# A change to a kernel

A Trainium2 kernel in raw Bass. Each change is traced through the code before it is run; then its result is given, and at the end why.

## The inputs

The reference program's inputs, by name, type and shape:

~~~text
x: float32 [8, 256, 64, 64]
L0_conv_w_qkv: float32 [768, 256, 1, 1]
L0_conv_w_dw: float32 [768, 1, 5, 5]
L0_conv_w_pw: float32 [768, 8, 1, 1]
L0_conv_w_proj: float32 [256, 512, 1, 1]
L0_conv_bn_gamma: float32 [256]
L0_conv_bn_beta: float32 [256]
L0_conv_bn_mean: float32 [256]
L0_conv_bn_var: float32 [256]
L0_ffn_gate_w: float32 [256, 8]
L0_ffn_gate_b: float32 [8]
L0_ffn_w1: float32 [8, 256, 1024]
L0_ffn_b1: float32 [8, 1024]
L0_ffn_w2: float32 [8, 1024, 256]
L0_ffn_b2: float32 [8, 256]
~~~

## The kernel

This version passes the check below. Parts that the changes do not touch are left out, as marked.

~~~python
import concourse.bass as bass
from concourse import mybir
from contextlib import ExitStack
B, CH, HW = 8, 256, 64
NTOK = HW * HW
KC = CH // 128
TILE = 512
NT = NTOK // TILE
BLK = 4
POS = BLK * BLK
NB = HW // BLK
GRID = NB + 1
GG = GRID * GRID
NGRID = POS * GG
NTRT = -(-NGRID // 128)
NTR = -(-NTRT // 4)
NCHUNK = 6
NG = 16
CHUNKS = [("k", 0), ("v", 0), ("k", 1), ("v", 1), ("q", 0), ("q", 1)]
FIRST_Q = 4
NPAIR = NG // 2
AHEAD = 4
HALVES = ((0, 0), (0, 1), (1, 0))
NE, CAP, FF = 8, 5120, 1024
FT = FF // 128
NSLOT = NE * CAP
TOKENS = B * NTOK
QUADS = TOKENS // TILE
NSB = CAP // TILE
# ... lines 30 to 36 stand in the diff
class Ring:
    def __init__(self, size, keys):
        self.size, self.at = size, {k: (n % size, n // size) for n, k in enumerate(keys)}
        assert len(keys) % size == 0
        self.per = len(keys) // size
    def __getitem__(self, key):
        return self.at[key]
def nothing(*_):
    pass
def hold(eng, sem, value):
    eng.wait_ge(sem, value)
    eng.nop(nofuse=True)
# ... lines 49 to 105 left out
def psum_rings():
    main, turn = [], []
    layer_norm(dict(mu=lambda u: main.append(("mu", u)), norm=lambda u: main.append(("norm", u)),
                    var=nothing, root=nothing, recip=nothing))
    image(dict(ln=nothing, recip=nothing, prep=nothing, out=nothing, vka=nothing,
               qkv=lambda t: main.extend(("qkv", t, w) for w in range(NT)),
               tr=lambda t: turn.extend(("tr", t, m) for m in range(NTR)),
# ... lines 113 to 124 stand in the diff
    ALU, ACT, AX = mybir.AluOpType, mybir.ActivationFunctionType, mybir.AxisListType
    G, T = psum_rings()
    with ExitStack() as ctx:
        def sb(name, shape, dt=f32):
            return ctx.enter_context(nc.sbuf_tensor(name, shape, dt))
        def under(*specs):
            with ExitStack() as shared:
                return [shared.enter_context(nc.sbuf_tensor(*spec)) for spec in specs]
        def sem(name):
            return ctx.enter_context(nc.semaphore(name))
        xt = [sb(f"xt{i}", [128, KC, TILE]) for i in range(2)]
        xn = sb("xn", [128, KC, NTOK])
# ... lines 137 to 161 stand in the diff
        bnr = sb("bnr", [128, 4, CH])
        gate = sb("gate", [128, KC, NE])
        gate_b = sb("gate_b", [128, NE])
        carry = sb("carry", [128, NE])
        small = sb("small", [128, 2, 4, 24])
        stat = sb("stat", [128, 2, 4, 16])
        sidx = sb("sidx", [128, 4, 4], u32)
        con = sb("con", [128, NCON])
# ... lines 170 to 175 stand in the diff
        std = [kt[0:8, i * 256:(i + 1) * 256] for i in range(2)]
# ... lines 177 to 182 stand in the diff
        sq = [cif[:, 2048 + i * 1024:3072 + i * 1024].rearrange("p (k n) -> p k n", k=KC) for i in range(2)]
# ... lines 184 to 190 stand in the diff
        Kb = ctx.enter_context(nc.psum_tensor("K0", [128, 512], f32))
        Sb = [Kb, Vb[0]]
        g_full = [sem(f"g_full{i}") for i in range(3)]
        g_out = [sem(f"g_out{i}") for i in range(3)]
        t_full = [sem(f"t_full{i}") for i in range(2)]
        t_out = [sem(f"t_out{i}") for i in range(2)]
# ... lines 197 to 202 stand in the diff
        begin_at_1 = [*g_out, *t_out, *v_out]
        prime = sb("prime", [128, 10, NE])
        xt_in = [sem(f"xt_in{i}") for i in range(2)]
        sq_done = sem("sq_done")
        ss_done, root_done, inv_done = sem("ss_done"), sem("root_done"), sem("inv_done")
        ci_in = [sem(f"ci_in{g}") for g in range(NG)]
        dwt_in = [sem(f"dwt_in{i}") for i in range(2)]
        toep_done = sem("toep_done")
        toep_high, toep_split = sem("toep_high"), sem("toep_split")
# ... lines 212 to 223 left out
        def full(eng, b, key):
            bank, n = G[key]
            eng.wait_ge(g_full[bank], b * G.per + n + 1)
            return Gb[bank], g_out[bank]
        def tfull(eng, b, key):
            bank, n = T[key]
            eng.wait_ge(t_full[bank], b * T.per + n + 1)
            return Tb[bank], t_out[bank]
        def emptied(eng, b, key):
            bank, n = G[key]
            hold(eng, g_out[bank], b * G.per + n + 2)
# ... lines 235 to 240 stand in the diff
            return xn[:, :, :].rearrange("p k (s n) -> p k s n", s=POS)[:, :, :, 32 * u:32 * u + 32]
        def grid_view(w):
            qy, pair = w // 2, w % 2
# ... lines 244 to 247 left out
        @block.sync
        def _(sp):
            loads = [(con[:, :], D["con"]), (wq[:, :, :, :], D["wq"]), (wp[:, :, :], D["wp"]), (pwt[:, :, :, :], D["pw"]),
# ... lines 251 to 257 stand in the diff
            for i, first in enumerate([*qe_out, *y1_out]):
                sp.dma_start(prime[:, i, :], D["gate_b"].to_broadcast([128, NE])).then_inc(first, 16)
            with sp.Fori(0, B) as b:
# ... lines 261 to 268 left out
                def load_dwt(t_):
                    if t_ < 2:
                        hold(sp, toep_done, b * 96 + 1)
# ... lines 272 to 291 stand in the diff
                                     qe[:, g % 4, :]).then_inc(qe_out[g % 4], 16)
                load_x(("ln", 0))
                load_x(("ln", 1))
                load_dwt(0)
# ... lines 296 to 314 stand in the diff
                    emptied(sp, b, ("proj", u, 0))
                    emptied(sp, b, ("proj", u, 1))
                    sp.dma_start(D["y1"][bass.ds(b * NTOK + u * TILE, TILE), :].rearrange("(j p) d -> p j d", p=128),
# ... lines 318 to 323 left out
        def _(pool):
            for first in [*begin_at_1, k_out, toep_done, carried]:
                pool.sem_inc(first, 1)
            for i, first in enumerate(sc_out):
# ... lines 328 to 334 stand in the diff
            nc.gpsimd.memset(eps[:, 0:1], 1e-6).then_inc(setup, 1)
            nc.gpsimd.memset(eps[:, 1:2], 1e-5).then_inc(setup, 1)
            nc.gpsimd.memset(eps[:, 2:3], 1e-15).then_inc(setup, 1)
            hold(pool, w_in, W_IN)
            hold(pool, zfill, 16 * (NSLOT // 512))
# ... lines 340 to 350 stand in the diff
                for u in range(NT):
                    hold(pool, sidx_done, b * 8 + u + 1)
                    for j in range(4):
                        nc.gpsimd.indirect_dma_start(
                            out=D["slots"], out_offset=bass.IndirectOffsetOnAxis(ap=sidx[:, u % 4, j:j + 1], axis=0),
                            in_=tn[u % 4][:, j, :], in_offset=None,
                            bounds_check=NSLOT - 1, oob_is_err=False).then_inc(sc_out[u % 4], 16)
# ... lines 358 to 360 left out
        def _(pe):
            def bank(b, key):
                i, n = G[key]
                pe.wait_ge(g_out[i], b * G.per + n + 1)
                return Gb[i], g_full[i]
            def tbank(b, key):
                i, n = T[key]
                pe.wait_ge(t_out[i], b * T.per + n + 1)
                return Tb[i], t_full[i]
            mm = nc.tensor.matmul
            pe.sem_inc(conv_done, 16)
            pe.wait_ge(w_in, W_IN)
            pe.wait_ge(setup, 8 + 4)
            with pe.Fori(0, B) as b:
                def mu(u):
# ... lines 376 to 378 left out
                    for k in range(KC):
                        last = mm(o[:, :], mean_w[:, :], xt[s][:, k, :], start=k == 0, stop=k == 1)
                    last.then_inc(done, 1)
                def var(u):
# ... lines 383 to 385 left out
                    for h in range(2):
                        at = 7 - (2 * (u % 4) + h)
                        for k in range(KC):
                            last = mm(Sb[u // 4][0:8, 0:256], c_["row7"][:, at:at + 8], sq[u % 2][:, k, 256 * h:256 * h + 256],
                                      start=u % 4 + h + k == 0, stop=u % 4 + h + k == 5)
                    last.then_inc(ss_done, 1)
                def norm(u):
# ... lines 393 to 395 left out
                    for h in range(2):
                        r = 2 * (u % 4) + h
                        last = mm(o[:, 256 * h:256 * h + 256], ident[0:8, r:r + 1].to_broadcast([8, 128]), std[u // 4],
# ... lines 399 to 404 left out
                def qkv(t_):
# ... lines 406 to 408 left out
                    for w in range(NT):
                        o, done = bank(b, ("qkv", t_, w))
                        for k in range(KC):
                            last = mm(o[:, :], wq[:, k, t_, :], xn[:, k, w * TILE:(w + 1) * TILE],
                                      start=k == 0, stop=k == 1)
                        last.then_inc(done, 1)
                def tr(t_):
                    kind, h = CHUNKS[t_]
                    grid_ready(pe, b, t_)
                    def own_vk(m4):
                        i, n = T[("tr", t_, m4)]
                        pe.wait_ge(t_out[i], b * T.per + n + 2)
                        for j, m, n_ in tiles_of(m4):
                            last = mm(Kb[:, 0:129], ktn[0:n_, m, :], vt[0:n_, m4 % 2, j, :], start=m == 0, stop=m == NTRT - 1)
                        if m4 == NTR - 1:
                            last.then_inc(k_full, 1)
# ... lines 425 to 427 left out
                    for m4 in range(NTR):
                        o, done = tbank(b, ("tr", t_, m4))
                        for j, m, n_ in tiles_of(m4):
                            last = nc.tensor.transpose(o[0:n_, 128 * j:128 * j + 128], flat[:, 128 * m:128 * m + n_], ident)
                        last.then_inc(done, 1)
# ... lines 433 to 436 left out
                def conv(t_, half):
                    for g in range(8 * half, 8 * half + 8):
                        n = NG * t_ + g
                        i = (n // 2) % 2
                        if g % 2 == 0:
                            pe.wait_ge(in_split, b * 48 + n // 2 + 1)
                            pe.wait_ge(toep_split, b * 48 + n // 2 + 1)
                            pe.wait_ge(v_out[i], b * 24 + n // 4 + 1)
                        o = Vb[i]
                        at = 256 * (g % 2)
# ... lines 447 to 455 stand in the diff
                            turn_conv(t_, g // 2 - 1)
                def turn_conv(t_, p):
                    n = NG * t_ + 2 * p
                    pe.wait_ge(v_out[(n // 2) % 2], b * 24 + n // 4 + 2)
                    o, done = tbank(b, ("ct", t_, p))
                    for i in range(4):
                        last = nc.tensor.transpose(o[:, 128 * i:128 * i + 128],
                                                   qe[:, (2 * p + i // 2) % 4, 128 * (i % 2):128 * (i % 2) + 128], ident)
                    last.then_inc(done, 1)
                def vka(h):
                    pe.wait_ge(k_out, b * 4 + 2 * h + 2)
                    for p in (6, 7):
                        i, n = T[("ct", 2 * h + 1, p)]
                        pe.wait_ge(t_out[i], b * T.per + n + 2)
                    for m in range(32):
                        hf, s = m // POS, m % POS
                        last = mm(Kb[:, 0:129], kta[:, hf, s, :], vta[:, hf, s, :], start=m == 0, stop=m == 31)
                    last.then_inc(k_full, 1)
                def out():
                    for i in range(4):
                        pe.wait_ge(qe_out[i], b * 128 + 128 + 16)
                    pe.wait_ge(k_out, b * 4 + 5)
# ... lines 478 to 487 stand in the diff
                        mm(o[:, :], vk[:, c, :], tile_of(c, s), start=True, stop=True).then_inc(done, 1)
                        if c == 0:
# ... lines 490 to 495 stand in the diff
                    pe.wait_ge(xt_in[sl], (b * XT.per + n) * 16 + 16)
                    for i in range(2):
                        o, done = bank(b, ("proj", s, i))
                        for j in range(2):
                            at = (2 * i + j) * 128
# ... lines 501 to 503 left out
                            for k in range(KC):
                                last = mm(oo[:, 128 * k:128 * k + 128], xt[sl][:, k, at:at + 128], ident,
                                          start=False, stop=k == 1)
                        last.then_inc(done, 1)
                def turn(s):
                    pe.wait_ge(tn_done, b * NT + s + 1)
                    for k in range(KC):
                        o, done = tbank(b, ("tn", s, k))
# ... lines 512 to 537 stand in the diff
        def pairs_ahead(t_, p):
            n = NPAIR * t_ + p
            last = NPAIR * (FIRST_Q if t_ < FIRST_Q else NCHUNK)
            return [n + 1] if n + 1 < last else [], [n + AHEAD] if n + AHEAD < last else []
        def conv_evacuation(eng, b, t_, half, mine, relu, copy, split):
            kind, h = CHUNKS[t_]
            for p in range(4 * half, 4 * half + 4):
# ... lines 545 to 552 left out
                eng.wait_ge(conv_done, b * 96 + n + 2 + 16)
                if kind != "q" and p >= 2:
                    j, m = T[("ct", t_, p - 2)]
                    eng.wait_ge(t_full[j], b * T.per + m + 1)
                elif kind != "q" and t_ > 0 or t_ == 4 and p < 2:
                    j, m = T[("ct", t_ - 1, 6 + p)]
                    eng.wait_ge(t_full[j], b * T.per + m + 1)
# ... lines 560 to 578 left out
        def _(act):
            A = nc.scalar.activation
            act.wait_ge(zset, 1)
            for i in range(NSLOT * CH // (128 * 1024)):
                act.dma_start(D["slots"][i * 512:(i + 1) * 512, :].rearrange("(p r) d -> p (r d)", p=128),
                              zero).then_inc(zfill, 16)
            act.wait_ge(setup, 8)
            act.wait_ge(bn_eps, 1)
            A(bnr[:, 3, :], bnr[:, 3, :], ACT.Sqrt, bias=eps[:, 1:2]).then_inc(bn_sd, 1)
            with act.Fori(0, B) as b:
                def relu(dst, src, done):
                    A(dst, src, ACT.Relu).then_inc(done, 1)
# ... lines 591 to 594 left out
                def mu(u):
# ... lines 596 to 598 left out
                    A(sq[u % 2].rearrange("p k (s n) -> p k s n", s=POS), block_rows(u), ACT.Square).then_inc(sq_done, 1)
                def root(half):
                    act.wait_ge(ss_done, b * NT + 4 * half + 4)
                    A(std[half], Sb[half][0:8, 0:256], ACT.Sqrt, bias=eps[0:8, 0:1]).then_inc(root_done, 1)
                def ln():
                    layer_norm(dict(mu=mu, var=nothing, root=root, recip=nothing, norm=nothing))
                def qkv(t_):
                    kind, h = CHUNKS[t_]
                    for w in range(0, NT, 2):
# ... lines 608 to 623 stand in the diff
                            act.wait_ge(ci_in[g + i], b * 96 + 16 * (t_ + 1))
                        A(conv_hi[t_ >= FIRST_Q][:, g:g + 2, :, :], conv_in[:, g:g + 2, :, :].bitcast(f32), ACT.Copy)\
                            .then_inc(in_high, 1)
# ... lines 627 to 632 stand in the diff
                        o, done = tfull(act, b, ("tr", t_, m4))
                        o = o[:, :].rearrange("p (j c) -> p j c", j=4)
                        n, rows = len(tiles_of(m4)), tiles_of(m4)[-1][2]
                        if CHUNKS[t_][0] == "k":
                            relu(ktn[0:rows, 4 * m4:4 * m4 + n, :], o[0:rows, 0:n, :], done)
# ... lines 638 to 647 stand in the diff
                            emptied(act, b, ("inv", s, c - 2))
                        elif s:
                            emptied(act, b, ("inv", s - 1, c + 2))
                        o, done = full(act, b, ("num", s, c))
                        A(num[c % 2], o[:, :], ACT.Copy).then_inc(done, 1)
                def proj(s):
                    act.wait_ge(var_done, b * NT + s + 1)
                    A(stat[:, s % 2, :, 8:9], stat[:, s % 2, :, 7:8], ACT.Sqrt, bias=eps[:, 1:2]).then_inc(sd_done, 1)
                def turn(s):
                    for k in range(KC):
                        o, done = tfull(act, b, ("tn", s, k))
                        A(tnt[:, k, :], o[:, :], ACT.Copy).then_inc(done, 1)
                image(dict(ln=ln, qkv=qkv, tr=tr, prep=prep, out=nothing, vka=nothing, den=dens, attend=attend, proj=proj,
                           turn=turn, logit=nothing, recip=nothing, rank=nothing, flush=lambda t_: turned(act, b, t_, 7, 0, copy),
                           conv=lambda t_, half: conv_evacuation(act, b, t_, half, 0, relu, copy, split)))
        @block.vector
        def _(dve):
# ... lines 665 to 671 left out
            dve.wait_ge(setup, 8)
# ... lines 673 to 675 left out
            link0(V.tensor_tensor(bnr[:, 0, :], bnr[:, 0, :], bnr[:, 3, :], ALU.mult))
            link0(V.tensor_tensor(bnr[:, 2, :], bnr[:, 2, :], bnr[:, 0, :], ALU.mult))
# ... lines 678 to 684 stand in the diff
                def link(ins):
                    here[0] += 1
# ... lines 687 to 694 left out
                def mu(u):
                    s, n = XT[("ln", u)]
                    dve.wait_ge(xt_in[s], (b * XT.per + n) * 16 + 16)
# ... lines 698 to 705 left out
                def inverse(half):
                    dve.wait_ge(root_done, b * 2 + half + 1)
                    V.reciprocal(std[half], std[half]).then_inc(inv_done, 1)
                def norm(u):
                    o, done = full(dve, b, ("norm", u))
                    V.tensor_tensor(block_rows(u), block_rows(u), o[:, :].rearrange("p (o s n) -> p o s n", o=1, s=POS)
                                    .to_broadcast([128, KC, POS, 2 * NB]), ALU.mult).then_inc(done, 1)
                def ln():
                    layer_norm(dict(mu=mu, var=nothing, root=nothing, recip=inverse, norm=norm))
                def qkv(t_):
                    kind, h = CHUNKS[t_]
                    for w in range(1, NT, 2):
# ... lines 718 to 725 stand in the diff
                    h, conv = c % 2, c // 2
                    dve.wait_ge(k_full, b * 4 + 2 * h + conv + 1)
# ... lines 728 to 739 stand in the diff
                        V.tensor_tensor(conv_in[:, g:g + 2, :, :], conv_in[:, g:g + 2, :, :].bitcast(f32),
                                        conv_hi[t_ >= FIRST_Q][:, g:g + 2, :, :], ALU.subtract).then_inc(in_split, 1)
                def prep(t_):
                    split([NPAIR * t_], range(NPAIR * t_, NPAIR * t_ + AHEAD))
                def tr(t_):
# ... lines 745 to 751 left out
                            copy(vt[0:rows, m4 % 2, 0:n, 0:128], o[0:rows, 0:n, :], done)
                    if CHUNKS[t_][0] == "v":
# ... lines 754 to 760 stand in the diff
                def attend(s):
                    for c in range(4):
                        o, done = full(dve, b, ("inv", s, c))
# ... lines 764 to 770 left out
                def proj(s):
                    dve.wait_ge(y1_out[s % 2], (b * 4 + s // 2) * 16 + 16)
                    for i in range(2):
                        o, done = full(dve, b, ("proj", s, i))
                        V.tensor_tensor(y1[s % 2][:, 2 * i:2 * i + 2, :], o[:, :].rearrange("p (j d) -> p j d", j=2),
                                        bias[:, :].rearrange("p (o d) -> p o d", o=1).to_broadcast([128, 2, CH]),
                                        ALU.add).then_inc(done, 1)
# ... lines 778 to 790 left out
                    for j in range(4):
                        ins = V.tensor_scalar(tn[s % 4][:, j, :], y1[s % 2][:, j, :], st[:, j, 6:7], st[:, j, 14:15],
# ... lines 793 to 806 stand in the diff
                    link(V.tensor_tensor(cand, cand, over4(c_["rev"]), ALU.mult))
                    link(V.tensor_reduce(st[:, :, 10:11], cand, AX.X, ALU.max))
# ... lines 809 to 818 stand in the diff
                                         carry[:, :].rearrange("p (o e) -> p o e", o=1).to_broadcast([128, 4, NE]), ALU.add))
                    V.tensor_tensor(carry[:, :], carry[:, :], o[:, 32:32 + NE], ALU.add).then_inc(carried, 1)
                    link(V.tensor_tensor(pos, pos, oh, ALU.mult))
# ... lines 822 to 830 left out
                    V.tensor_tensor(sidx[:, s % 4, :].rearrange("p (j o) -> p j o", o=1), st[:, :, 11:12], st[:, :, 13:14],
                                    ALU.add).then_inc(sidx_done, 1)
# ... lines 833 to 836 left out
def experts(nc, D):
# ... lines 838 to 841 left out
    with ExitStack() as ctx:
        def sb(name, shape, dt=f32):
            return ctx.enter_context(nc.sbuf_tensor(name, shape, dt))
        def sem(name):
            return ctx.enter_context(nc.semaphore(name))
# ... lines 847 to 857 left out
        ident = sb("ident2", [128, 128])
        prime = sb("prime2", [128, 2, NE])
        Rb = [ctx.enter_context(nc.psum_tensor(f"R{i}", [128, 512], f32)) for i in range(2)]
        Hb = [ctx.enter_context(nc.psum_tensor(f"H{i}", [128, 512], f32)) for i in range(4)]
        Yb = [ctx.enter_context(nc.psum_tensor(f"Y{i}", [128, 512], f32)) for i in range(2)]
# ... lines 863 to 915 left out
        def _(pe):
            mm = nc.tensor.matmul
            pe.wait_ge(id_in, 16)
            with pe.Fori(0, NE // 2) as ep:
                def turn(m):
                    pe.wait_ge(rows_in[m % 2], (ep * NSB + m // 2 + 1) * 16)
                    for k in range(KC):
                        pe.wait_ge(r_out[k], ep * PER + m + 1)
                        for j in range(4):
                            last = nc.tensor.transpose(Rb[k][:, 128 * j:128 * j + 128], rows[m % 2][:, j, 128 * k:128 * k + 128],
                                                       ident[:, :])
                        last.then_inc(r_full[k], 1)
                def first(m):
# ... lines 929 to 933 left out
                    for f in range(FT):
                        pe.wait_ge(h_out[f % 4], 2 * (ep * PER + m) + f // 4 + 1)
                        for k in range(KC):
                            for hw, hx in HALVES:
                                last = mm(Hb[f % 4][:, :], w1[par][hw][:, k, 128 * f:128 * f + 128], rowt[s][hx][:, k, :],
# ... lines 939 to 984 left out
                def split(par, layer):
                    src, dst = ((w1s, w1[par]), (w2s, w2[par]))[layer]
                    dve.wait_ge(w_in[layer], (ep * 4 + 2 * par + 2) * 16)
                    V.tensor_copy(dst[0][:, :, :], src[:, :, :]).then_inc(w_hi, 1)
                    dve.wait_ge(w_hi, ep * 4 + 2 * par + layer + 1)
                    V.tensor_tensor(dst[1][:, :, :], src[:, :, :], dst[0][:, :, :], ALU.subtract).then_inc(w_split, 1)
# ... lines 991 to 1019 left out
def combine(nc, keep, D, out):
# ... lines 1021 to 1023 left out
    with ExitStack() as ctx:
        def sb(name, shape, dt=f32):
            return ctx.enter_context(nc.sbuf_tensor(name, shape, dt))
        def sem(name):
            return ctx.enter_context(nc.semaphore(name))
# ... lines 1029 to 1039 left out
        ident = sb("ident3", [128, 128])
        prime = sb("prime3", [128, 2, NE])
        Pb = [ctx.enter_context(nc.psum_tensor(f"P{i}", [128, 512], f32)) for i in range(4)]
# ... lines 1043 to 1091 left out
        def _(pe):
            pe.wait_ge(id_in, 16)
            with pe.Fori(0, B) as b:
                for u in range(NT):
                    pe.wait_ge(z_done, b * NT + u + 1 + NS)
                    for k in range(KC):
                        i = 2 * (u % 2) + k
                        pe.wait_ge(p_out[i], b * 4 + u // 2 + 1)
                        for j in range(4):
                            last = nc.tensor.transpose(Pb[i][:, 128 * j:128 * j + 128], v[u % 2][:, j, 128 * k:128 * k + 128],
# ... lines 1102 to 1104 left out
        def _(act):
            A = nc.scalar.activation
# ... lines 1107 to 1126 left out
        def _(dve):
# ... lines 1128 to 1134 left out
            with dve.Fori(0, B) as b:
# ... lines 1136 to 1140 left out
                for u in range(NT + 1):
                    if u < NT:
# ... lines 1143 to 1152 left out
                        V.tensor_tensor(vv, ll, yy, ALU.add).then_inc(z_done, 1)
# ... lines 1154 to 1163 left out
def metaformer(nc, D, out):
    f32, u32 = mybir.dt.float32, mybir.dt.uint32
    D["slots"] = nc.dram_tensor("slots", (NSLOT, CH), f32, kind="Internal").ap()
    D["ybuf"] = nc.dram_tensor("ybuf", (NSLOT, CH), f32, kind="Internal").ap()
    D["y1"] = nc.dram_tensor("y1", (TOKENS, CH), f32, kind="Internal").ap()
    with ExitStack() as ctx:
        keep = (ctx.enter_context(nc.sbuf_tensor("dlog", [128, TOKENS // 128, NE], f32)),
                ctx.enter_context(nc.sbuf_tensor("kept", [128, TOKENS // 128], f32)),
                ctx.enter_context(nc.sbuf_tensor("gidx", [128, TOKENS // 128], u32)))
# ... lines 1173 to 1175 left out
def constants():
    import numpy as np
    con = np.zeros((128, NCON), np.float32)
# ... lines 1179 to 1196 stand in the diff
    wq = np.asarray(w_qkv).reshape(768, CH)[ch]
    wq = wq.transpose(2, 0, 1).reshape(KC, 128, NCHUNK, 128).transpose(1, 0, 2, 3)
    wp = np.asarray(w_proj).reshape(CH, 512).T.reshape(4, 128, CH).transpose(1, 0, 2)
    pad = np.zeros((768, 11, 11), np.float32)
    pad[:, 3:8, 3:8] = np.asarray(w_dw).reshape(768, 5, 5)
    py, qa, qq = np.arange(4), np.arange(2), np.arange(4)
# ... lines 1203 to 1211 left out
def kernel(**inputs):
# ... lines 1213 to 1216 left out
    arrays = lay_out(i["x"], i["L0_conv_w_qkv"], i["L0_conv_w_dw"], i["L0_conv_w_pw"], i["L0_conv_w_proj"],
                     i["L0_ffn_gate_w"], i["L0_ffn_b1"])
    for name in ("bn_gamma", "bn_beta", "bn_mean", "bn_var"):
# ... lines 1220 to 1226 stand in the diff
    out = nc.dram_tensor("out", (B, CH, NTOK), mybir.dt.float32, kind="ExternalOutput").ap()
    metaformer(nc, D, out)
    r = run_bass_kernel_spmd(nc, [arrays], core_ids=[0])
    return np.asarray(r.results[0]["out"]).reshape(B, CH, HW, HW)
~~~

## The check

Each version is built for the chip and then run in the instruction-level simulator with its race detector on. The run must end, and the outputs must be finite and agree with the reference within bounds. A version can fail by a data race, a semaphore race, a deadlock, NaN or inf, wrong values, a read of memory that it has not written, or a refusal by the build. The simulator fills memory that was never written with NaN and refuses most reads of bytes that still belong to an earlier tile.

## Change 1, to the kernel above

~~~diff
--- before.py
+++ after.py
@@ -30,7 +30,7 @@
 FMAX = 3.4028234663852886e38
 CON = {}
 _at = 0
-for _name, _n in (("ident", 128), ("gmask", 128), ("tri", 128), ("gm16", 16), ("carry0", NE), ("rev", NE), ("row7", 15)):
+for _name, _n in (("ident", 128), ("gmask", 128), ("gm16", 16), ("carry0", NE), ("rev", NE), ("row7", 15)):
     CON[_name] = (_at, _at + _n)
     _at += _n
 NCON = _at
@@ -113,12 +113,11 @@
                conv=lambda t, half: turn.extend(("ct", t, p - 1) for p in range(4 * half, 4 * half + 4)
                                                 if p and CHUNKS[t][0] != "q"),
                flush=lambda t: turn.append(("ct", t, 7)),
-               den=lambda s: main.append(("den", s)),
+               den=nothing,
                attend=lambda s: main.extend((k, s, c) for c in range(4) for k in ("num", "inv")),
                proj=lambda s: main.extend(("proj", s, i) for i in range(2)),
                turn=lambda s: turn.extend(("tn", s, k) for k in range(2)),
-               logit=lambda s: main.append(("logit", s)),
-               rank=lambda s: main.append(("rank", s))))
+               logit=nothing, rank=lambda s: turn.append(("rank", s))))
     return Ring(3, main), Ring(2, turn)
 def mixer_and_dispatch(nc, keep, D):
     f32, f32r, u32 = mybir.dt.float32, mybir.dt.float32r, mybir.dt.uint32
@@ -137,25 +136,26 @@
         grid = sb("grid", [128, BLK, BLK, GRID, GRID])
         [conv_in] = under(("conv_in", [128, NG, GRID, GRID], f32r))
         late = sb("late", [128, NG * GG])
-        [toep_lo] = under(("toep_lo", [128, 4, 4, 128], f32r))
-        toep = sb("toep", [128, 4, 4, 128])
+        [toep_lo] = under(("toep_lo", [128, 2, 2, 4, 128], f32r))
+        toep = sb("toep", [128, 2, 2, 4, 128])
         dwt = sb("dwt", [128, 2, NG, 64])
         pwt = sb("pwt", [128, NCHUNK, NG, 8])
         [conv_hi_b] = under(("conv_hi_b", [128, NG, GRID, GRID], f32r))
         kt = sb("kt", [128, NTRT * 128])
-        [toep_hi_b] = under(("toep_hi_b", [128, 4, 4, 128], f32r))
+        toep_hi_b, toep_lo_b = under(("toep_hi_b", [128, 2, 2, 4, 128], f32r), ("toep_lo_b", [128, 2, 4, 128], f32r))
         kta = sb("kta", [128, 2, POS, 128])
         vt = sb("vt", [128, 2, 4, 129])
         [rec] = under(("rec", [128, 2, TILE], f32r))
         qe = sb("qe", [128, 4, 256])
-        conv_hi_a, toep_hi_a = under(("conv_hi_a", [128, NG, GRID, GRID], f32r), ("toep_hi_a", [128, 4, 4, 128], f32r))
+        conv_hi_a, toep_hi_a, toep_lo_a = under(("conv_hi_a", [128, NG, GRID, GRID], f32r),
+                                                ("toep_hi_a", [128, 2, 2, 4, 128], f32r), ("toep_lo_a", [128, 2, 4, 128], f32r))
         q0 = sb("q0", [128, 2, NTOK])
         wq = sb("wq", [128, KC, NCHUNK, 128])
         wp = sb("wp", [128, 4, CH])
         vk = sb("vk", [128, 4, 128])
         dn = sb("dn", [128, 4, 64])
-        spread = sb("spread", [128, 4, 128], f32r)
-        ones = sb("ones", [128, 128])
+        zeros_and_ones = sb("zeros_and_ones", [128, 6, 128], f32r)
+        chosen = sb("chosen", [128, 2, 5, NE], f32r)
         mean_w = sb("mean_w", [128, 128])
         eps = sb("eps", [128, 3])
         bias = sb("bias", [128, CH])
@@ -170,6 +170,8 @@
         dlog, kept, gidx = keep
         c_ = {k: con[:, a:b] for k, (a, b) in CON.items()}
         ident = c_["ident"]
+        spread = zeros_and_ones[:, 0:4, :]
+        tri, ones = zeros_and_ones[:, 4, :], zeros_and_ones[:, 5, :]
         ktn = kt[:, :].rearrange("p (m c) -> p m c", m=NTRT)
         vta = kt[:, 0:32 * 129].rearrange("p (h s c) -> p h s c", h=2, s=POS)
         ktf = kta[:, :, :, :].rearrange("p h s c -> p (h s c)")
@@ -177,6 +179,8 @@
         den = [kt[0:64, i * 512:(i + 1) * 512] for i in range(2)]
         tnt = kt[:, 1024:2048].rearrange("p (k n) -> p k n", k=KC)
         conv_hi, toep_hi = [conv_hi_a, conv_hi_b], [toep_hi_a, toep_hi_b]
+        toep_third = [a[:, at:at + 1024].rearrange("p (g q m) -> p g q m", g=2, q=4)
+                      for a, at in ((q0[:, :, :].rearrange("p h n -> p (h n)"), NG * GG + 2048), (ktf, 2048))]
         cif = late[:, :]
         y1 = [cif[:, i * 1024:(i + 1) * 1024].rearrange("p (j d) -> p j d", j=4) for i in range(2)]
         ao = [a.rearrange("p (c n) -> p c n", c=4) for a in (cif[:, 2048:4096], kt[:, 2048:4096])]
@@ -184,7 +188,7 @@
         num = [cif[:, 4096:4608], kt[:, 4096:4608]]
         tn = [ktf[:, i * 1024:(i + 1) * 1024].rearrange("p (j d) -> p j d", j=4) for i in range(4)]
         qr = [q0[:, 0, :], xn[:, 0, :], q0[:, 1, :], xn[:, 1, :]]
-        zero = q0[:, 1, NTOK - 1024:NTOK]
+        zero = q0[:, 0, 0:1024]
         Gb = [ctx.enter_context(nc.psum_tensor(f"G{i}", [128, 512], f32)) for i in range(3)]
         Vb = [ctx.enter_context(nc.psum_tensor(f"V{i}", [128, 512], f32)) for i in range(2)]
         Tb = [ctx.enter_context(nc.psum_tensor(f"T{i}", [128, 512], f32)) for i in range(2)]
@@ -197,6 +201,8 @@
         v_out = [sem(f"v_out{i}") for i in range(2)]
         conv_done = sem("conv_done")
         k_full, k_out = sem("k_full"), sem("k_out")
+        den_full, den_out = sem("den_full"), sem("den_out")
+        logit_full, logit_out = sem("logit_full"), sem("logit_out")
         w_in = sem("w_in")
         setup = sem("setup")
         zset, zfill = sem("zset"), sem("zfill")
@@ -235,6 +241,11 @@
         def grid_ready(eng, b, t_):
             for w in (NT - 3, NT - 2, NT - 1):
                 emptied(eng, b, ("qkv", t_, w))
+        def matrices(n):
+            late_ = n >= NPAIR * FIRST_Q
+            made = toep[:, n % 3, :, :, :] if n % 3 < 2 else toep_third[late_]
+            low = toep_lo[:, n % 3, :, :, :] if n % 3 < 2 else (toep_lo_a, toep_lo_b)[late_][:, :, :, :]
+            return made, toep_hi[late_][:, n % 2, :, :, :], low
         def tiles_of(m4):
             return [(j, 4 * m4 + j, min(128, NGRID - 128 * (4 * m4 + j))) for j in range(4) if 4 * m4 + j < NTRT]
         def block_rows(u):
@@ -251,7 +262,7 @@
                      (gate[:, :, :], D["gate_w"]), (gate_b[:, :], D["gate_b"].to_broadcast([128, NE]))]
             loads += [(bnr[:, i, :], D[k].to_broadcast([128, CH])) for i, k in
                       enumerate(("bn_gamma", "bn_beta", "bn_mean", "bn_var"))]
-            loads += [(kt[:, 0:4 * 128], D["spread"])]
+            loads += [(kt[:, 0:6 * 128], D["zeros_and_ones"])]
             for dst, src in loads:
                 sp.dma_start(dst, src).then_inc(w_in, 16)
             assert 16 * len(loads) == W_IN
@@ -272,20 +283,20 @@
                     else:
                         hold(sp, toep_done, b * 96 + 16 * (t_ - 1) + 1)
                     sp.dma_start(dwt[:, t_ % 2, :, :], D["dw"][t_, :, :, :]).then_inc(dwt_in[t_ % 2], 16)
-                def regroup(t_, half):
-                    if half == 0:
+                def regroup(t_, p):
+                    if p == 0:
                         grid_ready(sp, b, t_)
                         if t_ == 0:
                             for i in range(2):
                                 hold(sp, y1_out[i], b * 64 + 16)
-                    for g in range(8 * half, 8 * half + 8):
+                    for g in (2 * p, 2 * p + 1):
                         hold(sp, conv_done, b * 96 + 16 * t_ + g + 1)
                         sp.dma_start(conv_in[:, g, :, :].rearrange("p i j -> p (i j)").bitcast(f32),
                                      grid[8 * g:8 * g + 8, :, :, :, :].rearrange("p y x i j -> p (y x) (i j)"))\
                             .then_inc(ci_in[g], 16)
-                def q_back(t_, half):
+                def q_back(t_, p):
                     h = CHUNKS[t_][1]
-                    for g in range(8 * half, 8 * half + 8):
+                    for g in (2 * p, 2 * p + 1):
                         n = NG * t_ + g
                         hold(sp, v_out[(n // 2) % 2], b * 24 + n // 4 + 2)
                         sp.dma_start(qr[2 + h][8 * g:8 * g + 8, :].rearrange("p (s n) -> p s n", s=POS),
@@ -296,19 +307,23 @@
                 load_dwt(1)
                 for u in range(2, NT):
                     load_x(("ln", u))
-                regroup(0, 0)
-                regroup(0, 1)
+                for p in range(NPAIR):
+                    regroup(0, p)
                 for t_ in range(1, NCHUNK):
-                    if CHUNKS[t_ - 1][0] == "q":
-                        q_back(t_ - 1, 0)
-                    regroup(t_, 0)
-                    if CHUNKS[t_ - 1][0] == "q":
-                        q_back(t_ - 1, 1)
-                    regroup(t_, 1)
+                    sends_q = CHUNKS[t_ - 1][0] == "q"
+                    if sends_q:
+                        for p in range(NPAIR // 2):
+                            q_back(t_ - 1, p)
+                    for p in range(NPAIR // 2):
+                        regroup(t_, p)
+                    for p in range(NPAIR // 2, NPAIR):
+                        regroup(t_, p)
+                        if sends_q:
+                            q_back(t_ - 1, p)
                     if t_ + 1 < NCHUNK:
                         load_dwt(t_ + 1)
-                q_back(5, 0)
-                q_back(5, 1)
+                for p in range(NPAIR):
+                    q_back(NCHUNK - 1, p)
                 load_x(("proj", 0))
                 load_x(("proj", 1))
                 for u in range(NT):
@@ -328,7 +343,7 @@
                 pool.dma_start(prime[:, 6 + i, :], D["gate_b"].to_broadcast([128, NE])).then_inc(first, 16)
             nc.gpsimd.memset(zero, 0.0).then_inc(zset, 1)
             nc.gpsimd.memset(grid[:, :, :, :, :], 0.0).then_inc(setup, 1)
-            nc.gpsimd.memset(ones[:, :], 1.0).then_inc(setup, 1)
+            nc.gpsimd.memset(chosen[:, :, :, :].bitcast(f32), 0.0).then_inc(setup, 1)
             nc.gpsimd.memset(mean_w[:, :], 1.0 / CH).then_inc(setup, 1)
             nc.gpsimd.memset(dn[:, :, :], 0.0).then_inc(setup, 1)
             nc.gpsimd.memset(vt[:, :, :, 128:129], 1.0).then_inc(setup, 1)
@@ -340,11 +355,13 @@
             with pool.Fori(0, B) as b:
                 for t_ in range(NCHUNK):
                     hold(pool, dwt_in[t_ % 2], b * 48 + 16 * (t_ // 2) + 16)
+                    if t_ == FIRST_Q:
+                        hold(pool, k_full, b * 4 + 4)
                     for g in range(NG):
                         n = NG * t_ + g
-                        hold(pool, conv_done, b * 96 + n + 13)
+                        hold(pool, conv_done, b * 96 + n + 11)
                         nc.gpsimd.tensor_tensor(
-                            toep[:, n % 4, :, :].rearrange("p q (c s) -> p q c s", c=8),
+                            matrices(n // 2)[0][:, n % 2, :, :].rearrange("p q (c s) -> p q c s", c=8),
                             dwt[:, t_ % 2, g, :].rearrange("p (q o s) -> p q o s", q=4, o=1).to_broadcast([128, 4, 8, POS]),
                             pwt[:, t_, g, :].rearrange("p (o c s) -> p o c s", o=1, s=1).to_broadcast([128, 4, 8, POS]),
                             ALU.mult).then_inc(toep_done, 1)
@@ -447,9 +464,9 @@
                         for q in range(4):
                             y, x = q // 2, q % 2
                             for hw, hx in HALVES:
-                                w = (toep_hi[t_ >= FIRST_Q], toep_lo)[hw]
+                                w = matrices(n // 2)[1 + hw]
                                 v = (conv_hi[t_ >= FIRST_Q], conv_in)[hx]
-                                last = mm(o[:, at:at + 256], w[:, n % 4, q, :], v[:, g, y:y + NB, x:x + NB],
+                                last = mm(o[:, at:at + 256], w[:, n % 2, q, :], v[:, g, y:y + NB, x:x + NB],
                                           start=q + hw + hx == 0, stop=q + hw == 4)
                         last.then_inc(conv_done, 1)
                         if g % 2 and g > 1 and CHUNKS[t_][0] != "q":
@@ -478,10 +495,11 @@
                 def tile_of(c, s):
                     return qr[c].rearrange("p (s n) -> p s n", s=POS)[:, :, 32 * s:32 * s + 32]
                 def dens(s):
-                    o, done = bank(b, ("den", s))
+                    if s >= 2:
+                        pe.wait_ge(den_out, b * NT + s - 1)
                     for c in range(4):
-                        last = mm(o[0:64, :], dn[:, c, :], tile_of(c, s), start=c == 0, stop=c == 3)
-                    last.then_inc(done, 1)
+                        last = mm(Vb[s % 2][0:64, :], dn[:, c, :], tile_of(c, s), start=c == 0, stop=c == 3)
+                    last.then_inc(den_full, 1)
                 def attend(s):
                     for c in range(4):
                         o, done = bank(b, ("num", s, c))
@@ -490,6 +508,8 @@
                             pe.wait_ge(rec_done, b * NT + s + 1)
                         o, done = bank(b, ("inv", s, c))
                         mm(o[:, :], spread[:, c, :], rec[:, s % 2, :], start=True, stop=True).then_inc(done, 1)
+                        if s >= 2 and c:
+                            logits_of(s - 2, [c - 1] if c < 3 else [2, 3])
                 def proj(s):
                     emptied(pe, b, ("inv", s, 3))
                     sl, n = XT[("proj", s)]
@@ -512,26 +532,29 @@
                         for j in range(4):
                             last = nc.tensor.transpose(o[:, 128 * j:128 * j + 128], tn[s % 4][:, j, 128 * k:128 * k + 128], ident)
                         last.then_inc(done, 1)
+                def logits_of(s, js):
+                    if js[0] == 0:
+                        for k in range(KC):
+                            i, n = T[("tn", s, k)]
+                            pe.wait_ge(t_out[i], b * T.per + n + 2)
+                        if s:
+                            pe.wait_ge(logit_out, b * NT + s)
+                    for j in js:
+                        for k in range(KC):
+                            last = mm(Kb[:, NE * j:NE * j + NE], tnt[:, k, 128 * j:128 * j + 128], gate[:, k, :],
+                                      start=k == 0, stop=k == 1)
+                    if js[-1] == 3:
+                        last.then_inc(logit_full, 1)
                 def logit(s):
-                    o, done = bank(b, ("logit", s))
-                    for k in range(KC):
-                        i, n = T[("tn", s, k)]
-                        pe.wait_ge(t_out[i], b * T.per + n + 2)
-                    for j in range(4):
-                        for k in range(KC):
-                            last = mm(o[:, NE * j:NE * j + NE], tnt[:, k, 128 * j:128 * j + 128], gate[:, k, :],
-                                      start=k == 0, stop=k == 1)
-                    last.then_inc(done, 1)
+                    if s + 2 >= NT:
+                        logits_of(s, range(4))
                 def rank(s):
                     pe.wait_ge(oh_done, b * NT + s + 1)
-                    oh = small[:, s % 2, :, 0:NE]
-                    o, done = bank(b, ("rank", s))
-                    mm(o[:, 0:32], c_["tri"], oh, start=True, stop=False)
-                    for j in range(3):
-                        for jj in range(j + 1, 4):
-                            mm(o[:, NE * jj:NE * jj + NE], ones[:, :], oh[:, j, :], start=False, stop=(j == 2))
+                    o, done = tbank(b, ("rank", s))
+                    mm(o[:, 0:5 * NE], tri, chosen[:, s % 2, :, :], start=True, stop=False)
                     for j in range(4):
-                        last = mm(o[:, 32:32 + NE], ones[:, :], oh[:, j, :], start=j == 0, stop=j == 3)
+                        last = mm(o[:, NE * (j + 1):5 * NE], ones, chosen[:, s % 2, j:j + 1, :].to_broadcast([128, 4 - j, NE]),
+                                  start=False, stop=j == 3)
                     last.then_inc(done, 1)
                 image(dict(ln=ln, qkv=qkv, tr=tr, prep=nothing, conv=conv, flush=lambda t_: turn_conv(t_, 7), vka=vka, out=out,
                            den=dens, recip=nothing, attend=attend, proj=proj, turn=turn, logit=logit, rank=rank))
@@ -608,16 +631,14 @@
                         o, done = full(act, b, ("qkv", t_, w))
                         ins = A(grid_view(w), o[:, :].rearrange("p (x i j) -> p x i j", x=2, i=NB), ACT.Copy)
                         if kind == "q":
-                            if t_ == 4 and w == 0:
-                                act.wait_ge(zfill, 16 * (NSLOT // 512))
                             ins = A(qr[h][:, w * TILE:(w + 1) * TILE], o[:, :], ACT.Relu)
                         ins.then_inc(done, 1)
-                def split(matrices, inputs):
-                    for n in matrices:
+                def split(pairs, inputs):
+                    for n in pairs:
                         act.wait_ge(toep_done, b * 96 + 2 * n + 3)
-                        at = 2 * (n % 2)
-                        A(toep_hi[n >= NPAIR * FIRST_Q][:, at:at + 2, :, :], toep[:, at:at + 2, :, :], ACT.Copy)\
-                            .then_inc(toep_high, 1)
+                        act.wait_ge(conv_done, b * 96 + 2 * n + 14)
+                        made, high, low = matrices(n)
+                        A(high, made, ACT.Copy).then_inc(toep_high, 1)
                     for n in inputs:
                         g, t_ = 2 * (n % NPAIR), n // NPAIR
                         for i in range(2):
@@ -627,6 +648,8 @@
                 def prep(t_):
                     if t_ == FIRST_Q:
                         act.wait_ge(k_full, b * 4 + 4)
+                    else:
+                        act.wait_ge(zfill, 16 * (NSLOT // 512))
                     split([NPAIR * t_], range(NPAIR * t_, NPAIR * t_ + AHEAD))
                 def tr(t_):
                     for m4 in range(0, NTR, 2):
@@ -638,10 +661,10 @@
                         else:
                             copy(vt[0:rows, m4 % 2, 0:n, 0:128], o[0:rows, 0:n, :], done)
                 def dens(s):
-                    o, done = full(act, b, ("den", s))
+                    act.wait_ge(den_full, b * NT + s + 1)
                     if s >= 2:
                         full(act, b, ("inv", s - 2, 3))
-                    A(den[s % 2], o[0:64, :], ACT.Identity, bias=eps[0:64, 2:3]).then_inc(done, 1)
+                    A(den[s % 2], Vb[s % 2][0:64, :], ACT.Identity, bias=eps[0:64, 2:3]).then_inc(den_out, 1)
                 def attend(s):
                     for c in range(4):
                         if c >= 2:
@@ -678,7 +701,7 @@
             V.tensor_tensor(bias[:, :], bnr[:, 1, :], bnr[:, 2, :], ALU.subtract).then_inc(setup, 1)
             V.tensor_tensor(wp[:, :, :], wp[:, :, :], bnr[:, 0:1, :].to_broadcast([128, 4, CH]), ALU.mult).then_inc(setup, 1)
             V.tensor_copy(carry[:, :], c_["carry0"]).then_inc(setup, 1)
-            V.tensor_copy(spread[:, :, :], kt[:, 0:4 * 128].rearrange("p (c m) -> p c m", c=4)).then_inc(setup, 1)
+            V.tensor_copy(zeros_and_ones[:, :, :], kt[:, 0:6 * 128].rearrange("p (c m) -> p c m", c=6)).then_inc(setup, 1)
             dve.wait_ge(setup, 12)
             with dve.Fori(0, B) as b:
                 here = [0]
@@ -718,8 +741,6 @@
                         o, done = full(dve, b, ("qkv", t_, w))
                         ins = V.tensor_copy(grid_view(w), o[:, :].rearrange("p (x i j) -> p x i j", x=2, i=NB))
                         if kind == "q":
-                            if t_ == 4 and w == 1:
-                                dve.wait_ge(zfill, 16 * (NSLOT // 512))
                             ins = V.tensor_scalar_max(qr[h][:, w * TILE:(w + 1) * TILE], o[:, :], 0.0)
                         ins.then_inc(done, 1)
                 def kv(c):
@@ -728,12 +749,11 @@
                     V.tensor_tensor(vk[:, c, :], Kb[:, 0:128], c_["gmask"], ALU.mult)
                     V.tensor_scalar(dn[:, c, 16 * c:16 * c + 16], c_["gm16"], Kb[:, 128:129], None, ALU.mult)\
                         .then_inc(k_out, 1)
-                def split(matrices, inputs):
-                    for n in matrices:
+                def split(pairs, inputs):
+                    for n in pairs:
                         dve.wait_ge(toep_high, b * 48 + n + 1)
-                        at = 2 * (n % 2)
-                        V.tensor_tensor(toep_lo[:, at:at + 2, :, :], toep[:, at:at + 2, :, :],
-                                        toep_hi[n >= NPAIR * FIRST_Q][:, at:at + 2, :, :], ALU.subtract).then_inc(toep_split, 1)
+                        made, high, low = matrices(n)
+                        V.tensor_tensor(low, made, high, ALU.subtract).then_inc(toep_split, 1)
                     for n in inputs:
                         g, t_ = 2 * (n % NPAIR), n // NPAIR
                         dve.wait_ge(in_high, b * 48 + n + 1)
@@ -754,7 +774,7 @@
                         kv(CHUNKS[t_][1])
                         V.memset(vta[:, :, :, 128:129], 1.0)
                 def recip(s):
-                    emptied(dve, b, ("den", s))
+                    dve.wait_ge(den_out, b * NT + s + 1)
                     link(V.reciprocal(den[s % 2], den[s % 2]))
                     link(V.tensor_copy(rec[0:64, s % 2, :], den[s % 2]))
                     V.tensor_tensor(rec[64:128, s % 2, :], den[s % 2], rec[0:64, s % 2, :], ALU.subtract).then_inc(rec_done, 1)
@@ -793,14 +813,14 @@
                                               ALU.subtract, ALU.mult)
                     ins.then_inc(tn_done, 1)
                 def logit(s):
-                    o, done = full(dve, b, ("logit", s))
+                    dve.wait_ge(logit_full, b * NT + s + 1)
                     st, sm = stat[:, s % 2, :, :], small[:, s % 2, :, :]
-                    oh, lg, cand = sm[:, :, 0:8], sm[:, :, 8:16], sm[:, :, 16:24]
+                    oh, lg, cand = chosen[:, s % 2, 0:4, :], sm[:, :, 8:16], sm[:, :, 16:24]
                     d = dlog[:, bass.ds(b * 32 + 4 * s, 4), :]
                     over4 = lambda a: a.rearrange("p (o e) -> p o e", o=1).to_broadcast([128, 4, NE])
-                    V.tensor_tensor(lg, o[:, 0:32].rearrange("p (j e) -> p j e", j=4), over4(gate_b[:, :]),
-                                    ALU.add).then_inc(done, 1)
-                    emptied(dve, b, ("logit", s))
+                    V.tensor_tensor(lg, Kb[:, 0:32].rearrange("p (j e) -> p j e", j=4), over4(gate_b[:, :]),
+                                    ALU.add).then_inc(logit_out, 1)
+                    dve.wait_ge(logit_out, b * NT + s + 1)
                     link(V.tensor_reduce(st[:, :, 9:10], lg, AX.X, ALU.max))
                     link(V.tensor_tensor(d, lg, st[:, :, 9:10].to_broadcast([128, 4, NE]), ALU.subtract))
                     link(V.tensor_scalar(cand, d, 0.0, None, ALU.is_ge))
@@ -809,10 +829,10 @@
                     V.tensor_tensor(oh, over4(c_["rev"]), st[:, :, 10:11].to_broadcast([128, 4, NE]),
                                     ALU.is_equal).then_inc(oh_done, 1)
                 def rank(s):
-                    o, done = full(dve, b, ("rank", s))
+                    o, done = tfull(dve, b, ("rank", s))
                     dve.wait_ge(oh_done, b * NT + s + 1)
                     st, sm = stat[:, s % 2, :, :], small[:, s % 2, :, :]
-                    oh, pos = sm[:, :, 0:8], sm[:, :, 16:24]
+                    oh, pos = chosen[:, s % 2, 0:4, :], sm[:, :, 16:24]
                     at = bass.ds(b * 32 + 4 * s, 4)
                     dve.wait_ge(carried, b * NT + s + 1)
                     link(V.tensor_tensor(pos, o[:, 0:32].rearrange("p (j e) -> p j e", j=4),
@@ -1179,18 +1199,19 @@
     p = np.arange(128)
     con[:, slice(*CON["ident"])] = np.eye(128)
     con[:, slice(*CON["gmask"])] = p[:, None] // 8 == p[None, :] // 8
-    con[:, slice(*CON["tri"])] = p[:, None] <= p[None, :]
     con[:, slice(*CON["gm16"])] = p[:, None] // 8 == np.arange(16)[None, :]
     con[:, slice(*CON["carry0"])] = np.arange(NE)[None, :] * CAP - 1
     con[:, CON["row7"][0] + 7] = 1.0 / CH
     con[:, slice(*CON["rev"])] = NE - np.arange(NE)[None, :]
     return con
-def spread_rows():
+def zeros_and_ones():
     import numpy as np
-    p, w = np.arange(128), np.zeros((64, 4, 128), np.float32)
+    p, w = np.arange(128), np.zeros((128, 6, 128), np.float32)
     for c in range(4):
-        w[16 * c + p // 8, c, p] = 1.0
-    return np.concatenate([w, w]).reshape(128, 512)
+        w[16 * c + p // 8, c, p] = w[64 + 16 * c + p // 8, c, p] = 1.0
+    w[:, 4] = p[:, None] <= p[None, :]
+    w[:, 5] = 1.0
+    return w.reshape(128, 6 * 128)
 def lay_out(x, w_qkv, w_dw, w_pw, w_proj, gate_w, b1):
     import numpy as np
     ch = np.array([[24 * (16 * h + g) + 8 * "qkv".index(kind) + c for g in range(NG) for c in range(8)] for kind, h in CHUNKS])
@@ -1220,7 +1241,7 @@
         arrays[name] = np.asarray(i["L0_conv_" + name]).reshape(1, CH)
     arrays["gate_b"] = np.asarray(i["L0_ffn_gate_b"]).reshape(1, NE)
     arrays["w1"], arrays["w2"], arrays["b2"] = (np.asarray(i["L0_ffn_" + n]) for n in ("w1", "w2", "b2"))
-    arrays["con"], arrays["spread"] = constants(), spread_rows()
+    arrays["con"], arrays["zeros_and_ones"] = constants(), zeros_and_ones()
     arrays = {"in_" + k: np.ascontiguousarray(v) for k, v in arrays.items()}
     nc = bacc.Bacc("TRN2", target_bir_lowering=False, num_devices=1)
     D = {k[3:]: nc.dram_tensor(k, v.shape, mybir.dt.from_np(v.dtype), kind="ExternalInput").ap() for k, v in arrays.items()}
~~~

### Trace

1. Hunks in order.
- `CON` loses `tri`, so `NCON` shrinks by 128.
- `psum_rings`: den and logit leave `main`; rank moves to `turn`.
- SBUF: toep tensors become pair-shaped; `toep_lo_a`/`toep_lo_b`, `zeros_and_ones` and `chosen` are new; `ones` and `spread` become views.
- `toep_third` is new; `zero` moves to `q0[:, 0, 0:1024]`.
- Semaphores `den_full/out` and `logit_full/out`; helper `matrices`.
- SP: one load is wider; `regroup` and `q_back` go per pair, in a new order.
- Pool: memset of `chosen`, a `k_full` hold, threshold 13→11.
- PE: conv operands, `dens` in `Vb`, logits in `Kb` interleaved in `attend`, new rank matmuls.
- ACT/DVE: `zfill` waits leave qkv and one enters `prep`; `split` gains a `conv_done` wait; evacuations follow the new banks.
- Host constants follow.

2. Ring divisibility. `main`: mu 8, norm 8, qkv 6·8=48, num/inv 64, proj 16, in all 144 = 3·48. `turn` gains 8 to an even ring. The assert holds.

3. Space, in floats per partition: xt 2048, xn 8192, grid 4624, late 4624, toep 2048, dwt 2048, pwt 768, kt 37·128=4736, kta 4096, vt 1032, qe 1024, q0 8192, wq 1536, wp 1024, vk 512, dn 256, zeros_and_ones 768, chosen 80, mean_w 128, eps about 8, bias 256, bnr 1024, gates and carry 32, small 192, stat 128, sidx 16, con 304, prime 80, keep 2560. The sum is 52336, or 209344 bytes, against about 208 KiB. It fits.

4. Aliases. `under` frees its tensors, so the next `sb` starts at the same address. `toep_lo_a` lies at q0 offset 4624+2048=6672; `toep_third[0]` starts at `NG * GG + 2048` = 6672. `toep_lo_b` is at kta 2048; `toep_third[1]` is `ktf` from 2048. Does the subtract then destroy its input? It runs in place elementwise with equal shapes, as `toep_lo` under `toep` does. Ends are 7696≤8192 and 3072≤4096.

5. Matrix slots: three pairs, six matrices. Pool `hold(pool, conv_done, b * 96 + n + 11)`, less the initial 16, means n-5 convs finished, so matrix n-6 is done. n=6: one done. n=95: 90 done. 48 pairs divide by 3, so the image wrap keeps slots aligned. `toep_hi` has only two pair slots: `2 * n + 14` means 2n-2 convs done, so pair n-2 is finished. n=2: 2; n=47: 92. A cycle? The split for n+1 during evacuation of n needs pair n-1 only. Pool's pair n+1 needs pair n-2. No cycle there.

6. Does the early third, in `q0[:, 1, 2576:3600]`, race with the previous image's attention reads of `qr[2]`? Pool's conv count alone would allow it. Pair 2 follows pool's `dwt_in[0]` hold, though; SP issues `load_dwt(0)` only after the previous image's `emptied(sp, b, ("proj", u, 1))` up to u=7, and PE proj(7) follows attend(7). Ordered. Late third: pair 32 is the first (32%3=2), in kta. Its readers in `vka` end at `k_full` 4; `hold(pool, k_full, b * 4 + 4)` covers that. PE reaches `vka(1)` needing matrices of n<64 only, so the hold is no deadlock. `tn[2]`, on the same bytes, is written in the attention stage, after the convolutions.

7. `zero` now lies under `conv_hi_a`. Its first overwriter is ACT in `prep(0)`, behind `act.wait_ge(zfill, 16 * (NSLOT // 512))` = 80 fills. DVE's removed wait: DVE has already waited on `in_high`, which ACT raises after that wait. Pool holds `zfill` before its loop and so is safe on q0.

8. SP order at t_=5: q_back(4,0..3), regroup(5,0..3), then regroup(5,4), q_back(4,4) and so on. Can regroup(5,4) wait for something behind it? It needs conv g=8,9 of chunk 4. Pair 4 needs V0 from pair 2; evacuating pair 2 needs the qe slot of pair 0, already sent. For p=5, pair 3 needs pair 1. p=7: pair 7 needs evacuation 5, whose qe slot needs q_back 3. Input splits for chunk 5 pairs 0..3 come with evacuations 4..7, and those regroups are issued earlier. Progress is kept.

9. `dens` in `Vb`. `out` waits `qe_out` to 128+16, so every q evacuation has left V0 and V1. For s≥2 `den_out` ≥ s-1 means den(s-2) was read: s=2 waits 1, s=7 waits 6. Next image's `var` writes Vb[0] after PE's `rec_done` waits, which follow `den_out`. ACT and PE use alternating banks.

10. Logits in `Kb`. kv reads end at `k_out` b*4+5. logits_of(s) waits `logit_out` ≥ s, so logits(s-1) have been read. Slices: c=1→[0], c=2→[1], c=3→[2,3] for s-2 = 0..5; `logit` does 6 and 7. The next image's `var(0)` on Kb comes after rank(7), which waits `oh_done` 8, raised after DVE's Kb read. Each j group closes before the next `start`. The Trainium skill's PSUM page says `first_mm` clears bits, not data, so finished columns stay.

11. Would `logits_of(s - 2)` inside PE's attend(s) wait on a turn(s-2) issued later, or would DVE sit in logit(s-2) before its attend(s)? The order is set in `image`, left out. The guard `if s + 2 >= NT` fits logit(s-2) standing after attend(s). The printed lines show no contradiction. The single `tnt` likewise relies on turn(s-1) standing after this point.

12. Rank. `tri` over `chosen[:, s%2, :, :]` writes 40 columns and starts the group; then ones times oh_j is added to columns 8(j+1)..39 with 4-j broadcasts. Block jj gets tri·oh_jj plus earlier sums; block 4 is tri·0 plus all four. The fifth slot is zeroed by Pool before `setup`. The values 0 and 1 are exact in f32r. `o[:, 32:32+NE]` still holds totals. In the T ring, per-bank use is serial, so ACT and DVE increments cannot be mistaken for each other.

13. Build matters. The memset of `chosen` goes through `.bitcast(f32)`, as DMA writes to `conv_in` do; one-hots are written as f32r. Whether a builder check objects to the memset cannot be seen. W_IN keeps its number of loads; `setup` keeps its count, one memset replacing another. `kt[:, 0:6*128]` matches a 768-column source. The local name does not hide the host function in `kernel`.

14. No fault was found. The riskiest new access is Pool writing the third matrix into q0 and kta, closed by the dwt chain and `hold(pool, k_full, b * 4 + 4)`. The residual risk is the unseen stage order for interleaved logits, where a mismatch could give a deadlock or, on `tnt`, a race. The forecast is a pass.

Verdict before the run: it passes the check (chance of passing: 80 in 100).

### Result

The version passed the check.

## Why change 1 passed

A near version failed with a data race:

~~~text
RaceCondition: Single-core race (core 0)
WRITE(toep_hi_b) without proper synchronization with prior op READ(toep_hi_b) which is PE instruction #1352, but this WRITE is only synchronized with PE instructions through #1350.
Prior Instruction I-3526 :  PE Matmult out=[dt.float32@V1_set:[[512, 128], [1, 256]]] in=[dt.float32r@conv_in_set+578:[[4624, 128], [17, 16], [1, 16]], dt.float32r@toep_hi_b_set+1024:[[2048, 128], [1, 128]]] start_tensor_calc=False stop_tensor_calc=False tile_size=(128, 128) tile_position=(0, 0) 
[cut]
~~~

From that version to this one:

~~~diff
--- before.py
+++ after.py
@@ -637,4 +637,5 @@
                     for n in pairs:
                         act.wait_ge(toep_done, b * 96 + 2 * n + 3)
+                        act.wait_ge(conv_done, b * 96 + 2 * n + 14)
                         made, high, low = matrices(n)
                         A(high, made, ACT.Copy).then_inc(toep_high, 1)
~~~

The easiest place to break is the reuse of `toep_hi`. Change 1 gives `made` and `low` three pair slots through `n % 3`, but `high` keeps two, `toep_hi[late_][:, n % 2, :, :, :]`.

Pool's hold loosens from `b * 96 + n + 13` to `n + 11`. Before, the `toep_done` wait for pair n implied conv_done for matrix 2n+1: 2n+1+13-16 = 2n-2 convolutions finished. Pair n-2, the last reader of the high slot, was therefore done. Now the same wait implies only 2n-4, which proves only pair n-3 finished, so pair n-2 may still be read.

The added line, `act.wait_ge(conv_done, b * 96 + 2 * n + 14)`, restores 2n-2 directly, since `conv_done` starts at 16.

The near version lacks exactly that line. Its message names a PE read of `toep_hi_b` at +1024, which is slot 1. The other operand is `conv_in` at +578 = 2·289, so g=2, in bank V1. That fits pair 33 (or 41). The overwriter is likely ACT's `A(high, made, ACT.Copy)` for pair 35 (or 43). For pair 35, `toep_done` proves only 66 convolutions, through pair 32.

The rule is write after read across engines: from the message, with counts from the code.

The trace in hindsight. The forecast was right. Step 5 decided it: it kept two slots for `toep_hi` apart from three for the made matrices, and read `2 * n + 14` as 2n-2 convolutions, so pair n-2 is finished. It did not add that the looser Pool hold had removed the same guarantee from `toep_done`. Step 14 ranked Pool's third-matrix write as riskiest, although the near run broke at the high slot.

Step 11 rested on the left-out stage order in `image`, and step 13 left open the builder's view of the `chosen` memset. The result settles both for build and simulator. It settles nothing about a run on the chip.

To carry over. When a producer gets a deeper ring and a looser hold, recount every downstream buffer that kept its old depth: a wait on the producer's semaphore may no longer imply that the old slot's last reader has finished.
